# A change to a kernel

A Trainium2 kernel in raw Bass. Each change is traced through the code before it is run; then its result is given, and at the end why.

## The inputs

From the reference program:

~~~python
kernel_name = 'mk_perceiver_d1_seqx_r4_1ae3d5'
~~~

The reference program's inputs, by name, type and shape:

~~~text
x: float32 [2, 64, 256]
ctx_1024: float32 [2, 1024, 256]
L0_xattn_Wq: float32 [256, 1024]
L0_xattn_Wkv: float32 [256, 2048]
L0_xattn_null_key: float32 [64]
L0_xattn_null_value: float32 [64]
L0_xattn_Wout: float32 [1024, 256]
L0_xattn_bout: float32 [256]
L0_attn_Wq: float32 [256, 256]
L0_attn_Wk: float32 [256, 256]
L0_attn_Wv: float32 [256, 512]
L0_attn_Wg: float32 [256, 512]
L0_attn_Wgk1: float32 [256, 16]
L0_attn_Wgk2: float32 [16, 256]
L0_attn_bgk2: float32 [256]
L0_attn_Wo: float32 [512, 256]
L0_attn_g_norm_weight: float32 [128]
L0_ffn_wg: float32 [256, 8]
L0_ffn_fc1_w: float32 [8, 1024, 256]
L0_ffn_fc1_b: float32 [8, 1024]
L0_ffn_fc2_w: float32 [8, 1024, 256]
L0_ffn_fc2_b: float32 [8, 256]
L0_ffn_ln_gamma: float32 [256]
L0_ffn_ln_beta: float32 [256]
~~~

## The kernel

This version passes the check below. Parts that the changes do not touch are left out, as marked.

~~~python
from contextlib import ExitStack
import numpy as np
import concourse.bass as bass
from concourse import mybir
F32 = mybir.dt.float32
F32R = mybir.dt.float32r
BF16 = mybir.dt.bfloat16
F16 = mybir.dt.float16
U32 = mybir.dt.uint32
ALU = mybir.AluOpType
ACT = mybir.ActivationFunctionType
AX = mybir.AxisListType
P = 128
B, S, D = 2, 64, 256
NK = 1024
H, DH = 16, 64
INNER = H * DH
DC = D // P
CK = 256
NC = NK // CK
KT = CK // P
G = 2
HG = H // G
PG = HG // 2
NPAIR = H // 2
PK = PG // KT
LH, LDK, LDV, LR = 4, 64, 128, 16
UNIT = 1024.0
SCORE_SCALE = DH ** -0.5 / UNIT ** 2
LEVELS = [32, 16, 8, 4, 2, 1]
# ... lines 31 to 37 left out
LN_EPS = 1e-5
GATE_EPS = 1.1920929e-07
assert B * S == P and CAP <= SLOTS
C_EYE, C_ONES, C_STRICT, C_IOTA8, C_FIRST, C_MASK, C_DECAY, C_SLOT = 0, 128, 256, 384, 392, 400, 784, 1552
C_WIDTH = C_SLOT + E * SLOTS
def shape_constants():
    c = np.zeros((P, C_WIDTH), np.float32)
    t = np.arange(P)
    c[:, C_EYE:C_EYE + P] = np.eye(P)
    c[:, C_STRICT:C_STRICT + P] = t[:, None] < t[None, :]
    c[:, C_ONES:C_ONES + P] = 1.0
    c[:, C_IOTA8:C_IOTA8 + E] = np.arange(E)
    c[:, C_FIRST:C_FIRST + E] = np.arange(E) * SLOTS + 1
    for n, half in enumerate(LEVELS):
        block, right = t // (2 * half), t // half % 2 == 1
        edge = block * 2 * half + half
        cols = t[right]
        same = block[:, None] == block[None, cols]
        c[:, C_MASK + n * 64:C_MASK + (n + 1) * 64] = same & ~right[:, None]
        u, at = t[:, None], t[None, :]
        in_right = (u >= edge[None, :]) & (u <= at)
        in_left = (u > at) & (u < edge[None, :])
        c[:, C_DECAY + n * P:C_DECAY + (n + 1) * P] = np.where(right[None, :], in_right, in_left)
    c[:, C_SLOT:] = np.arange(1, E * SLOTS + 1)
    return c
def block_kernel(nc, a, out):
    with ExitStack() as whole:
        def sem(name):
            return whole.enter_context(nc.semaphore(name))
        def alloc(stack, name, shape, dt=F32):
            return stack.enter_context(nc.sbuf_tensor(name, shape, dt))
        ps = whole.enter_context(nc.psum_tensor("ps", [P, 8, 512], F32))
        def keep(name, shape, dt=F32):
            return alloc(whole, name, shape, dt)
        const = keep("const", [P, C_WIDTH])
        eye = const[:, C_EYE:C_EYE + P]
# ... lines 74 to 82 left out
        x0 = keep("x0", [P, D])
        x1 = keep("x1", [P, D + E])
        x2 = keep("x2", [P, D])
        xn = keep("xn", [P, D])
        xnT = keep("xnT", [P, DC, P])
        bout = keep("bout", [P, D])
# ... lines 89 to 91 left out
        stat = keep("stat", [P, 4, 16])
# ... lines 93 to 99 left out
        w_gk1 = keep("w_gk1", [P, DC, LR])
        w_gk2 = keep("w_gk2", [32, LH * LDK])
        w_route = keep("w_route", [P, DC, E])
# ... lines 103 to 113 stand in the diff
        ctx_h = alloc(attn_a, "ctx_h", [P, 2, KT, D], F32R)
        ctx_l = alloc(attn_a, "ctx_l", [P, 2, KT, D], F32R)
# ... lines 116 to 133 stand in the diff
        share = ex_sum[:].rearrange("p h b s -> p (h b s)").rearrange("p (g x j t) -> p g x j t", g=G, x=2, j=PG)[:, :, 0]
        attn_b.close()
        attn_a.close()
# ... lines 137 to 179 left out
        hT = alloc(moe, "hT", [P, 2, FC, 2, SLOTS])
        ysb = alloc(moe, "ysb", [P, 2, D])
# ... lines 182 to 189 stand in the diff
        ld_wk = [sem(f"ld_wk{i}") for i in range(G * KT)]
        ld_ctx = [sem(f"ld_ctx{n}") for n in range(B * NC)]
        ld_ctxT = [sem(f"ld_ctxT{n}") for n in range(B * NC)]
        ld_null = sem("ld_null")
        ld_null_v = sem("ld_null_v")
# ... lines 195 to 201 left out
        var_ready = sem("var_ready")
        rstd_ready = sem("rstd_ready")
        xn_ready = sem("xn_ready")
        xnT_psum = sem("xnT_psum")
# ... lines 206 to 219 stand in the diff
        first_high = sem("first_high")
        first_ready = sem("first_ready")
        ctx_high = sem("ctx_high")
# ... lines 223 to 230 left out
        esum_ready = sem("esum_ready")
# ... lines 232 to 235 left out
        share_ready = sem("share_ready")
# ... lines 237 to 301 left out
        units = [(b, c, g) for b in range(B) for c in range(NC) for g in range(G)]
        NU = len(units)
        STEPS = NU * KT
        AHEAD = KT + 1
# ... lines 306 to 319 stand in the diff
            def load_ctxT(n):
                if n >= 2:
                    if n == 2:
# ... lines 323 to 371 stand in the diff
                half = SLOTS * (e % 2)
                sp.dma_start(b2[half:half + SLOTS, e // 2, :],
                             a["b2"][e:e + 1, :].broadcast_to([SLOTS, D])).then_inc(ld_small, 16)
            load_ctxT(3)
            sp.dma_start(w_v[:], a["Wkv"][:, INNER:2 * INNER].rearrange("(c p) n -> p c n", p=P)).then_inc(ld_wv, 16)
            sp.dma_start(w_out[:], chunked("Wout")).then_inc(ld_wv, 16)
            load_ctx(3)
            load_ctxT(4)
            sp.dma_start(w_lq[:], chunked("lWq")).then_inc(ld_lin, 16)
            sp.dma_start(w_lk[:], chunked("lWk")).then_inc(ld_lin, 16)
            sp.dma_start(w_lv[:], chunked("lWv")).then_inc(ld_lin, 16)
            sp.dma_start(w_lg[:], chunked("lWg")).then_inc(ld_lin, 16)
            sp.dma_start(w_lo[:, :, 0:D], chunked("lWo")).then_inc(ld_lin, 16)
            sp.dma_start(w_loT[:], chunked("lWoT")).then_inc(ld_lin, 16)
            sp.dma_start(w_gk1[:], chunked("Wgk1")).then_inc(ld_lin, 16)
            sp.dma_start(w_gk2[0:LR + 1], a["Wgk2b"]).then_inc(ld_lin, 16)
            sp.dma_start(w_route[:], chunked("wg")).then_inc(ld_lin, 16)
# ... lines 389 to 392 left out
            for e in range(E):
                if e == 0:
                    sp.wait_ge(ctx_ready, B * NC)
                    sp.wait_ge(ctxT_ready, B * NC - 1)
                if e == 1:
                    sp.wait_ge(k_psum, STEPS)
                if e == 2:
                    sp.wait_ge(mix_done, STEPS)
                    sp.wait_ge(esum_ready, STEPS)
# ... lines 402 to 409 left out
        def _(pool):
            nc.gpsimd.memset(warmer[:], 0.5).then_inc(warmer_ready, 1)
            nc.gpsimd.memset(minus_half[:], -0.5).then_inc(half_ready, 1)
# ... lines 413 to 421 stand in the diff
            def low_ctx(n):
                pool.wait_ge(ctx_high, n + 1)
                low_part(ctx_l[:, n % 2], stage_n[:, n % 2], ctx_h[:, n % 2]).then_inc(ctx_ready, 1)
            for n in range(3):
# ... lines 426 to 450 stand in the diff
                    pool.wait_ge(wo_psum, 1)
                    nc.gpsimd.memset(lowT[:], 1.0).then_inc(zero_ready, 1)
                    nc.gpsimd.memset(lqT[:], 0.0).then_inc(zero_ready, 1)
                if n == 1:
                    pool.wait_ge(lk_ready, 1)
                    for pair, first, last in ((1, 0, 4), (0, 4, NL), (1, 4, NL)):
                        pool.wait_ge(dec_copy, 1 if first == 0 else 2)
                        dec = decay_p1[:] if first == 0 else decay_rest[:, pair]
                        nc.gpsimd.tensor_tensor(kx[:, pair, first:last], dec,
                                                lkT[:, pair].unsqueeze(1).broadcast_to([P, last - first, P]),
                                                ALU.mult).then_inc(kx_pool, 1)
                    pool.wait_ge(ms_ready, 1)
                    nc.gpsimd.tensor_tensor(lstat[:, 2], lstat[:, 1], minus_half[:], ALU.pow).then_inc(lr_ready, 1)
                if n == 2:
                    pool.wait_ge(xn_ready, 3)
                    low_part(xn_l[:], xn[:], xn_h[:]).then_inc(xn_split, 1)
                    nc.gpsimd.memset(hT[:].rearrange("p n c e s -> p (n c e) s")[:, :, CAP:SLOTS], 0.0).then_inc(zero_ready, 1)
            pool.wait_ge(var_ready, 4)
            nc.gpsimd.tensor_tensor(stat[:, 3, 9:10], stat[:, 3, 8:9], minus_half[:, 0:1], ALU.pow).then_inc(rstd_ready, 1)
        @block.scalar
        def _(act):
            seq = [0]
            def link(ins):
                seq[0] += 1
                ins.then_inc(act_seq, 1)
                act.wait_ge(act_seq, seq[0])
            def copy(dst, src, done):
# ... lines 478 to 484 stand in the diff
                if u >= 2:
                    act.wait_ge(s_psum, KT * (u - 1))
                full = ps[:, K_BANK + kp % 2]
                nc.scalar.activation(full, full, ACT.Tanh).then_inc(k_tanh, 1)
                act.wait_ge(k_tanh, kp + 1)
                for r in range(2):
                    rows = slice(64 * r, 64 * r + 64)
# ... lines 492 to 514 stand in the diff
                r = s % NE
                if s >= NE:
                    act.wait_ge(mix_done, s - NE + 1)
                full = ps[:, S_BANK + s % 2]
                nc.scalar.activation(ex_h[:, r], full, ACT.Exp, scale=SCORE_SCALE)
# ... lines 520 to 531 stand in the diff
                for half in range(DC):
                    copy(mixT[:, half, HG * g:HG * (g + 1), B - 1, :],
                         ps[:, mix_bank(half, g)].rearrange("p (h q) -> p h q", q=S), mixT_last)
            act.wait_ge(xnT_psum, 2)
            copy(xnT[:], ps[:, 0, 0:DC * P].rearrange("p (c t) -> p c t", c=DC), xnT_ready)
# ... lines 537 to 542 left out
            def decay_exp(dst, bank, done):
                nc.scalar.activation(dst, ps[:, bank], ACT.Exp, scale=1.0 / GATE_NORM).then_inc(done, 1)
# ... lines 545 to 577 left out
            for n in range(E // 2):
# ... lines 579 to 586 left out
                for half in range(2):
# ... lines 588 to 590 left out
                    nc.scalar.activation(ht[:, 4 * half:4 * half + 4], hu[:, 4 * half:4 * half + 4], ACT.Tanh,
                                         scale=0.5).then_inc(ht_ready, 1)
# ... lines 593 to 596 left out
        def _(dve):
            V = nc.vector
            seq = [0]
            def link(ins):
                seq[0] += 1
                ins.then_inc(dve_seq, 1)
                dve.wait_ge(dve_seq, seq[0])
            def norm_stats(n, src):
                link(V.bn_stats(stat[:, n, 0:6], src))
                link(V.bn_aggr(stat[:, n, 6:8], stat[:, n, 0:6]))
                V.tensor_scalar(stat[:, n, 8:9], stat[:, n, 7:8], LN_EPS, None, ALU.add).then_inc(var_ready, 1)
            def normalise(n, dst, src):
                dve.wait_ge(rstd_ready, n + 1)
                return V.tensor_scalar(dst, src, stat[:, n, 6:7], stat[:, n, 9:10], ALU.subtract, ALU.mult)
# ... lines 611 to 617 stand in the diff
                if n >= 2:
                    dve.wait_ge(k_psum, G * KT * (n - 1))
                V.tensor_copy(ctxT_h[:, n % 2], stage_t[:, n % 2]).then_inc(ctxT_high, 1)
            def high_ctx(n):
                dve.wait_ge(ld_ctx[n], 16)
# ... lines 623 to 635 stand in the diff
                    mine, other = slice(64 * r, 64 * r + 64), slice(64 - 64 * r, 128 - 64 * r)
                    dve.wait_ge(k_high, 2 * kp + r + 1)
                    V.scalar_tensor_tensor(out=keys[other, u % 2, PK * i:PK * (i + 1), r],
                                           in0=ps[mine, K_BANK + kp % 2].rearrange("p (j n) -> p j n", j=PK), scalar=UNIT,
                                           in1=keys[mine, u % 2, PK * i:PK * (i + 1), r], op0=ALU.mult,
                                           op1=ALU.subtract).then_inc(k_ready, 1)
            def evacuate(u):
                b, c, g = units[u]
                dve.wait_ge(mix_done, KT * (u + 1))
                for half in range(DC):
                    V.tensor_copy(mixT[:, half, HG * g:HG * (g + 1), b, :],
                                  ps[:, mix_bank(half, g)].rearrange("p (h q) -> p h q", q=S)).then_inc(mixT_ready, 1)
# ... lines 648 to 687 stand in the diff
                for s in range(KT * u, KT * (u + 1)):
                    low_exponentials(s)
                    add_to_sum(s)
                for kp in range(KT * u + AHEAD, min(KT * (u + 1) + AHEAD, STEPS)):
# ... lines 692 to 697 stand in the diff
                    evacuate(u - 2)
            dve.wait_ge(ld_small, 16 * (5 + E))
# ... lines 700 to 712 stand in the diff
            norm_stats(1, ps[:, 2, 0:D])
# ... lines 714 to 720 stand in the diff
                                   in1=w_route[:], op0=ALU.mult, op1=ALU.add).then_inc(w_rc_ready, 1)
            queries = ps[:, 1, 0:2 * P].rearrange("p (j t) -> p j t", j=2)
            def scaled_queries(r):
                rows = slice(64 * r, 64 * r + 64)
                V.tensor_scalar(lqT[rows, :, r, :], queries[rows], LDK ** -0.5, None, ALU.mult).then_inc(qk_ready, 1)
            dve.wait_ge(gln_ready, 1)
            V.scalar_tensor_tensor(out=gate[:, 3], in0=ps[:, 3, D:2 * D], scalar=0.0, in1=gate[:, 2], op0=ALU.min,
                                   op1=ALU.subtract).then_inc(g_ready, 1)
# ... lines 729 to 732 left out
            V.tensor_scalar(x1[:, D:D + E], ps[:, 0, 0:E], stat[:, 1, 8:9], stat[:, 1, 9:10], ALU.mult,
                            ALU.mult).then_inc(x1_ready, 1)
# ... lines 735 to 754 left out
            for n, half in enumerate(LEVELS):
                dve.wait_ge(lev_psum, 1 + n // 2)
                at = 256 * (n % 2)
                src = ps[:, (1, 6, 7)[n // 2], at:at + 256].rearrange("p (h m l) -> p h m l", h=LH, l=half)
# ... lines 759 to 793 left out
            for k in range(2):
                ins = V.scalar_tensor_tensor(out=picked[:, k], in0=kept[:, k], scalar=1.0, in1=place[:, k],
                                             op0=ALU.mult, op1=ALU.mult, accum_out=slot[:, k:k + 1])
            link(ins)
            def one_hot(cols):
                link(V.tensor_scalar(onehot[:, cols], slot_no[:, cols], slot[:, 0:1], None, ALU.is_equal))
                V.scalar_tensor_tensor(out=onehot[:, cols], in0=slot_no[:, cols], scalar=slot[:, 1:2],
                                       in1=onehot[:, cols].bitcast(F32), op0=ALU.is_equal, op1=ALU.add).then_inc(oh_ready, 1)
            one_hot(slice(0, P))
            V.tensor_tensor(x2[:], ps[:, 4, 0:D], beta[:], ALU.add).then_inc(x2_ready, 1)
# ... lines 804 to 812 left out
            def gated_one_hot():
                for k in range(2):
                    ins = V.tensor_scalar(gated[:, k], slot_no, slot[:, k:k + 1], gates[:, k:k + 1], ALU.is_equal,
# ... lines 816 to 822 stand in the diff
                    dve.wait_ge(hidT_psum, 2 * n + half + 1)
                    if n >= 1:
                        dve.wait_ge(hT_ready, 2 * (n - 1) + half + 1)
                    bias = b1[:, 2 * n:2 * n + 2, chunks].rearrange("p e c -> p c e").unsqueeze(3)
                    V.tensor_tensor(hu[:, chunks],
                                    ps[:, 6 + half].rearrange("p (c e s) -> p c e s", c=4, e=2)[:, :, :, 0:CAP],
                                    bias.broadcast_to([P, 4, 2, CAP]), ALU.add).then_inc(hu_ready, 1)
                for half in range(2):
# ... lines 831 to 834 left out
                    V.scalar_tensor_tensor(out=hT[:, n % 2, chunks, :, 0:CAP], in0=ht[:, chunks], scalar=1.0,
                                           in1=hu[:, chunks], op0=ALU.add, op1=ALU.mult).then_inc(hT_ready, 1)
# ... lines 837 to 860 left out
        def _(pe):
            MM = nc.tensor.matmul
            def warm(n, bank):
                for _ in range(n):
                    MM(ps[:, bank], warmer[:, 0:P], warmer[:], start=True, stop=True)
            def transpose_xn(n):
# ... lines 867 to 869 left out
                last.then_inc(xnT_psum, 1)
# ... lines 871 to 875 left out
            def project_keys(kp):
                u, i = divmod(kp, KT)
                b, c, g = units[u]
                n = b * NC + c
                if n == 0:
                    pe.wait_ge(first_ready, 1)
                else:
                    pe.wait_ge(ctxT_ready, n)
                pe.wait_ge(wk_ready[KT * g + i], 1)
# ... lines 885 to 894 stand in the diff
                u, t = divmod(s, KT)
# ... lines 896 to 902 stand in the diff
                for j in range(PG):
                    for r in range(2):
                        for part in range(2):
                            last = MM(ps[:, S_BANK + s % 2, (2 * j + r) * S:(2 * j + r + 1) * S],
                                      keys[:, u % 2, j, r, t * P:(t + 1) * P],
                                      q_two[:, g, r, part, j, b * S:(b + 1) * S], start=part == 0, stop=part == 1)
                last.then_inc(s_psum, 1)
            def weighted_sum(s):
                u, t = divmod(s, KT)
                b, c, g = units[u]
                n = b * NC + c
                pe.wait_ge(el_ready, s + 1)
                pe.wait_ge(ctx_ready, n + 1)
                if b == 1 and c == 0 and t == 0:
                    pe.wait_ge(mixT_ready, DC * (g + 1))
                for half in range(DC):
                    cols = slice(half * P, (half + 1) * P)
                    last = split_product(ps[:, mix_bank(half, g)], [x[:, n % 2, t, cols] for x in (ctx_h, ctx_l)],
                                         [x[:, s % NE, :] for x in (ex_h, ex_l)], c == 0 and t == 0,
# ... lines 922 to 927 stand in the diff
                        h = HG * g + 2 * j + r
                        last = MM(ps[64 * r:64 * r + 64, den_bank(g), j * P:(j + 1) * P], ones[:, 0:DH],
                                  ex_sum[:, h].rearrange("p b q -> p (b q)"), start=True, stop=True)
                last.then_inc(den_psum, 1)
            def values(g):
# ... lines 933 to 938 stand in the diff
                            h = HG * g + 2 * j + r
                            last = MM(ps[64 * r:64 * r + 64, value_bank(g), j * P:(j + 1) * P],
                                      w_v[:, half, h * DH:(h + 1) * DH],
                                      mixT[:, half, h].rearrange("p b q -> p (b q)"), start=half == 0,
                                      stop=half == DC - 1)
                last.then_inc(o_psum, 1)
            def output(g):
                if g == 0:
                    pe.wait_ge(x0_ready, 1)
                    pe.wait_ge(mixT_last, DC)
                    MM(ps[:, 2, 0:D], eye, x0[:], start=True, stop=False)
                pe.wait_ge(o_ready, g + 1)
                for n in range(4 * g, 4 * g + 4):
# ... lines 952 to 990 stand in the diff
                    project_keys(kp)
# ... lines 992 to 999 stand in the diff
            weighted_sum(STEPS - 1)
            values(0)
# ... lines 1002 to 1005 left out
            pe.wait_ge(ld_const, 16)
# ... lines 1007 to 1012 left out
            pe.wait_ge(xnT_ready, 2)
# ... lines 1014 to 1044 left out
            def level(pair, n):
                half, at = LEVELS[n], 256 * (n % 2) + 128 * pair
# ... lines 1047 to 1169 left out
            turn(3)
            down(2)
            down(3)
# ... lines 1173 to 1179 stand in the diff
}
def kernel(**inputs):
    import concourse.bacc as _bacc
    from concourse.bass_utils import run_bass_kernel_spmd as _run
# ... lines 1184 to 1200 stand in the diff
        feed[f"in_{name}"] = x = np.ascontiguousarray(x)
        a[name] = nc.dram_tensor(f"in_{name}", x.shape, mybir.dt.from_np(x.dtype), kind="ExternalInput").ap()
    out = nc.dram_tensor("out_x", (P, D), F32, kind="ExternalOutput").ap()
# ... lines 1204 to 1206 left out
~~~

## The check

Each version is built for the chip and then run in the instruction-level simulator with its race detector on. The run must end, and the outputs must be finite and agree with the reference within bounds. A version can fail by a data race, a semaphore race, a deadlock, NaN or inf, wrong values, a read of memory that it has not written, or a refusal by the build. The simulator fills memory that was never written with NaN and refuses most reads of bytes that still belong to an earlier tile.

## Change 1, to the kernel above

~~~diff
--- before.py
+++ after.py
@@ -103,11 +103,11 @@
         b1 = keep("b1", [P, E, FC])
         b2 = keep("b2", [P, E // 2, D])
         attn_a = ExitStack()
-        w_k_stage = alloc(attn_a, "w_k_stage", [P, G, DC, INNER // G])
+        w_k_stage = alloc(attn_a, "w_k_stage", [P, G * KT, DC, PK * P])
         stage_t = alloc(attn_a, "stage_t", [P, 2, DC, CK])
         stage_n = alloc(attn_a, "stage_n", [P, 2, KT, D])
-        w_k_h = alloc(attn_a, "w_k_h", [P, G, DC, INNER // G], F32R)
-        w_k_l = alloc(attn_a, "w_k_l", [P, G, DC, INNER // G], F32R)
+        w_k_h = alloc(attn_a, "w_k_h", [P, G * KT, DC, PK * P], F32R)
+        w_k_l = alloc(attn_a, "w_k_l", [P, G * KT, DC, PK * P], F32R)
         ctxT_h = alloc(attn_a, "ctxT_h", [P, 2, DC, CK], F32R)
         ctxT_l = alloc(attn_a, "ctxT_l", [P, 2, DC, CK], F32R)
         keys = alloc(attn_a, "keys", [P, 2, PG, 2, CK], F16)
@@ -116,18 +116,18 @@
         NE = 4
         ex_h = alloc(attn_a, "ex_h", [P, NE, 512], F32R)
         ex_l = alloc(attn_a, "ex_l", [P, NE, 512], F32R)
-        q_split = alloc(attn_a, "q_split", [P, G, 2, PG, P], F16)
         q_two = alloc(attn_a, "q_two", [P, G, 2, 2, PG, P], F16)
-        null_k = alloc(attn_a, "null_k", [P, P])
-        null_kt = alloc(attn_a, "null_kt", [P, P])
-        qT = alloc(attn_a, "qT", [P, NPAIR, P])
-        alloc(attn_a, "rest_of_seven_experts", [P, 5888])
+        null_k = alloc(attn_a, "null_k", [P, DH])
+        null_kt = alloc(attn_a, "null_kt", [P, DH])
+        null_two = alloc(attn_a, "null_two", [P, DH], F16)
+        queries = alloc(attn_a, "queries", [P, H, 2, DH])
+        alloc(attn_a, "rest_of_seven_experts", [P, 5984])
         attn_b = ExitStack()
         w_v = alloc(attn_b, "w_v", [P, DC, INNER])
         w_out = alloc(attn_b, "w_out", [P, FC, D])
         mixT = alloc(attn_b, "mixT", [P, DC, H, B, S])
         ex_sum = alloc(attn_b, "ex_sum", [P, H, B, S])
-        w_q = mixT[:, 0].rearrange("p h b s -> p (h b s)").rearrange("p (c n) -> p c n", c=DC)
+        w_q = mixT[:, 0].rearrange("p h b s -> p (h b s)").rearrange("p (g c n) -> p g c n", g=G, c=DC)
         null_v = alloc(attn_b, "null_v", [P, 1])
         null_ex = alloc(attn_b, "null_ex", [P, NPAIR, P])
         mixedT = alloc(attn_b, "mixedT", [P, FC, P])
@@ -182,8 +182,6 @@
         ld_x = sem("ld_x")
         ld_eye = sem("ld_eye")
         ld_const = sem("ld_const")
-        null_sums = sem("null_sums")
-        null_values = sem("null_values")
         half_ready = sem("half_ready")
         warmer_ready = sem("warmer_ready")
         ld_wq = [sem(f"ld_wq{half}") for half in range(2)]
@@ -206,14 +204,15 @@
         xnT_ready = sem("xnT_ready")
         zero_ready = sem("zero_ready")
         q_high = sem("q_high")
-        q_low = sem("q_low")
+        q_ready = sem("q_ready")
         q_psum = sem("q_psum")
         q_tanh = sem("q_tanh")
-        ld_q = [sem(f"ld_q{g}") for g in range(G)]
+        qT_psum = sem("qT_psum")
         nk_tanh = sem("nk_tanh")
+        nk_ready = sem("nk_ready")
         null_psum = sem("null_psum")
         null_ready = sem("null_ready")
-        wk_high = sem("wk_high")
+        wk_high = [sem(f"wk_high{i}") for i in range(G * KT)]
         wk_ready = [sem(f"wk_ready{i}") for i in range(G * KT)]
         ctxT_high = sem("ctxT_high")
         ctxT_ready = sem("ctxT_ready")
@@ -306,14 +305,16 @@
         def mix_bank(half, g):
             return 2 * half + g
         K_BANK, S_BANK = 4, 6
-        NULL_BANK = (3, 0)
+        NULL_BANK = 5
+        Q_BANK = (1, 0, 2, 3)
+        SPREAD_BANK = (6, 7, 1, 0)
         Y_BANK = (2, 5)
         def den_bank(g):
             return (4, 6)[g]
         def value_bank(g):
             return (5, 7)[g]
         def w_k_piece(w, i):
-            return w[:, i // KT, :, (i % KT) * PK * P:(i % KT + 1) * PK * P]
+            return w[:, i]
         block = whole.enter_context(nc.Block())
         @block.sync
         def _(sp):
@@ -323,49 +324,33 @@
                         sp.wait_ge(first_ready, 1)
                     else:
                         sp.wait_ge(ctxT_ready, n - 2)
-                cols = slice(n * CK, (n + 1) * CK)
-                sp.dma_start(stage_t[:, n % 2], a["ctxT"][:, cols].rearrange("(c p) n -> p c n", p=P)).then_inc(ld_ctxT[n], 16)
+                sp.dma_start(stage_t[:, n % 2], a["ctxT"][n]).then_inc(ld_ctxT[n], 16)
             def load_ctx(n):
                 if n >= 2:
                     sp.wait_ge(ctx_ready, n - 1)
-                rows = slice(n * CK, (n + 1) * CK)
-                sp.dma_start(stage_n[:, n % 2], a["ctx"][rows].rearrange("(t p) d -> p t d", p=P)).then_inc(ld_ctx[n], 16)
-            def load_wk(i):
-                sp.dma_start(w_k_piece(w_k_stage, i),
-                             a["Wkv"][:, i * PK * P:(i + 1) * PK * P].rearrange("(c p) n -> p c n", p=P)).then_inc(ld_wk[i], 16)
+                sp.dma_start(stage_n[:, n % 2], a["ctx"][n]).then_inc(ld_ctx[n], 16)
             def chunked(name, p=P):
                 return a[name].rearrange("(c p) n -> p c n", p=p)
             def in_each_row(name):
                 return a[name].rearrange("(o d) -> o d", o=1).broadcast_to([P, a[name].shape[0]])
             sp.dma_start(x0[:], a["x"]).then_inc(ld_x, 16)
-            sp.dma_start(const[:, 0:C_STRICT], a["const"][:, 0:C_STRICT]).then_inc(ld_eye, 16)
-            load_wk(0)
+            sp.dma_start(w_q[:, 0], a["Wq"][0]).then_inc(ld_wq[0], 16)
+            sp.dma_start(w_k_piece(w_k_stage, 0), a["Wk"][0]).then_inc(ld_wk[0], 16)
             load_ctxT(0)
-            for half in range(2):
-                cols = slice(half * 512, (half + 1) * 512)
-                sp.dma_start(w_q[:, :, cols], chunked("Wq")[:, :, cols]).then_inc(ld_wq[half], 16)
-            load_wk(1)
+            sp.dma_start(w_q[:, 1], a["Wq"][1]).then_inc(ld_wq[1], 16)
+            for i in range(1, G * KT):
+                sp.dma_start(w_k_piece(w_k_stage, i), a["Wk"][i]).then_inc(ld_wk[i], 16)
+            load_ctxT(1)
+            load_ctx(0)
             sp.dma_start(null_k[:], a["null_k"]).then_inc(ld_null, 16)
             sp.dma_start(null_v[:], a["null_v"]).then_inc(ld_null_v, 16)
-            load_wk(2)
-            load_wk(3)
-            load_ctx(0)
-            load_ctxT(1)
             load_ctx(1)
-            sp.dma_start(const[:, C_STRICT:], a["const"][:, C_STRICT:]).then_inc(ld_const, 16)
+            sp.dma_start(const[:, C_ONES:], a["const"]).then_inc(ld_const, 16)
             sp.dma_start(bout[:], in_each_row("bout")).then_inc(ld_small, 16)
             sp.dma_start(gamma[:], in_each_row("gamma")).then_inc(ld_small, 16)
             sp.dma_start(beta[:], in_each_row("beta")).then_inc(ld_small, 16)
             sp.dma_start(gnorm[:], in_each_row("gnorm")).then_inc(ld_small, 16)
             sp.dma_start(b1[:], a["b1"]).then_inc(ld_small, 16)
-            def spread_queries(g):
-                sp.wait_ge(q_low, g + 1)
-                for r in range(2):
-                    for half in range(2):
-                        sp.dma_start(q_two[64 * half:64 * half + 64, g, r],
-                                     q_split[64 * r:64 * r + 64, g]).then_inc(ld_q[g], 16)
-            spread_queries(0)
-            spread_queries(1)
             load_ctxT(2)
             load_ctx(2)
             for e in range(E):
@@ -413,9 +398,17 @@
             pool.wait_ge(half_ready, 1)
             def low_part(dst, full, high):
                 return nc.gpsimd.tensor_tensor(dst, full, high.bitcast(F32), ALU.subtract)
-            def low_wk(i):
-                pool.wait_ge(wk_high, i + 1)
+            def split_wk(i):
+                pool.wait_ge(ld_wk[i], 16)
+                nc.gpsimd.tensor_copy(w_k_piece(w_k_h, i), w_k_piece(w_k_stage, i)).then_inc(wk_high[i], 1)
+                pool.wait_ge(wk_high[i], 1)
                 low_part(w_k_piece(w_k_l, i), w_k_piece(w_k_stage, i), w_k_piece(w_k_h, i)).then_inc(wk_ready[i], 1)
+            def high_ctxT(n):
+                pool.wait_ge(ld_ctxT[n], 16)
+                nc.gpsimd.tensor_copy(ctxT_h[:, n % 2], stage_t[:, n % 2]).then_inc(ctxT_high, 1)
+            def high_ctx(n):
+                pool.wait_ge(ld_ctx[n], 16)
+                nc.gpsimd.tensor_copy(ctx_h[:, n % 2], stage_n[:, n % 2]).then_inc(ctx_high, 1)
             def low_ctxT(n):
                 pool.wait_ge(ctxT_high, n)
                 low_part(ctxT_l[:, n % 2], stage_t[:, n % 2], ctxT_h[:, n % 2]).then_inc(ctxT_ready, 1)
@@ -426,25 +419,17 @@
                 pool.wait_ge(var_ready, n + 1)
                 nc.gpsimd.tensor_tensor(stat[:, n, 9:10], stat[:, n, 8:9], minus_half[:, 0:1], ALU.pow).then_inc(rstd_ready, 1)
                 if n == 0:
-                    nc.gpsimd.memset(ex_sum[:], 0.0).then_inc(zero_ready, 1)
-                    low_wk(2)
-                    low_wk(3)
+                    split_wk(1)
+                    split_wk(2)
+                    split_wk(3)
+                    high_ctxT(1)
                     low_ctxT(1)
-                    pool.wait_ge(zero_ready, 1)
-                    pool.wait_ge(ctxT_ready, 1)
-                    pool.wait_ge(null_ready, 2)
-                    for r in range(2):
-                        row = slice(64 * r, 64 * r + 1)
-                        heads = ex_sum[row].rearrange("p (j r) b q -> p r j (b q)", r=2)[:, r]
-                        nc.gpsimd.tensor_copy(heads, null_ex[row]).then_inc(null_sums, 1)
-                    pool.wait_ge(null_sums, 2)
+                    high_ctx(0)
                     low_ctx(0)
                     for n in range(1, B * NC):
                         if n + 1 < B * NC:
                             low_ctxT(n + 1)
                         low_ctx(n)
-                    pool.wait_ge(ld_null_v, 16)
-                    nc.gpsimd.tensor_scalar(null_ex[:], null_ex[:], null_v[:], None, ALU.mult).then_inc(null_values, 1)
                     pool.wait_ge(ld_const, 16)
                     nc.gpsimd.tensor_copy(strict_b[:], strict).then_inc(triangle_ready, 1)
                     nc.gpsimd.tensor_copy(ones_b[:], ones).then_inc(triangle_ready, 1)
@@ -478,7 +463,18 @@
                 nc.scalar.activation(dst, src, ACT.Copy).then_inc(done, 1)
             def split_wk(i):
                 act.wait_ge(ld_wk[i], 16)
-                copy(w_k_piece(w_k_h, i), w_k_piece(w_k_stage, i), wk_high)
+                copy(w_k_piece(w_k_h, i), w_k_piece(w_k_stage, i), wk_high[i])
+            def query_tanh(m):
+                act.wait_ge(q_psum, m + 1)
+                src = ps[:, Q_BANK[m], 0:CK].rearrange("p (h d) -> p h d", d=DH)
+                nc.scalar.activation(queries[:, 4 * m:4 * m + 4], src.unsqueeze(2).broadcast_to([P, 4, 2, DH]), ACT.Tanh,
+                                     scale=stat[:, 0, 9:10]).then_inc(q_tanh, 1)
+            def high_queries(m):
+                act.wait_ge(qT_psum, m + 1)
+                g, j = m // 2, 2 * (m % 2)
+                nc.scalar.activation(q_two[:, g, :, 0, j:j + 2, :].rearrange("p r j t -> p r (j t)"),
+                                     ps[:, SPREAD_BANK[m]].rearrange("p (r n) -> p r n", r=2), ACT.Copy,
+                                     scale=UNIT).then_inc(q_high, 1)
             def keys_tanh(kp):
                 u, i = divmod(kp, KT)
                 act.wait_ge(k_psum, kp + 1)
@@ -492,23 +488,15 @@
                     nc.scalar.activation(keys[rows, u % 2, PK * i:PK * (i + 1), r],
                                          full[rows].rearrange("p (j n) -> p j n", j=PK), ACT.Copy,
                                          scale=UNIT).then_inc(k_high, 1)
+            nc.scalar.dma_start(eye, a["eye"]).then_inc(ld_eye, 16)
             split_wk(0)
-            act.wait_ge(ld_ctxT[0], 16)
-            copy(ctxT_h[:, 0], stage_t[:, 0], first_high)
-            split_wk(1)
-            act.wait_ge(ld_null, 16)
-            nc.scalar.activation(null_kt[:], null_k[:], ACT.Tanh).then_inc(nk_tanh, 1)
+            act.wait_ge(rstd_ready, 1)
+            for m in range(4):
+                query_tanh(m)
             keys_tanh(0)
-            for j in range(2):
-                act.wait_ge(q_psum, j + 1)
-                src = ps[:, 1 + j].rearrange("p (j t) -> p j t", t=P)
-                nc.scalar.activation(qT[:, 4 * j:4 * j + 4], src, ACT.Tanh).then_inc(q_tanh, 1)
-                split_wk(2 + j)
             keys_tanh(1)
-            for j in range(2):
-                act.wait_ge(null_psum, j + 1)
-                nc.scalar.activation(null_ex[:, 4 * j:4 * j + 4], ps[:, NULL_BANK[j]].rearrange("p (j t) -> p j t", t=P),
-                                     ACT.Exp, scale=DH ** -0.5).then_inc(null_ready, 1)
+            high_queries(2)
+            high_queries(3)
             keys_tanh(2)
             def exponentials(s):
                 act.wait_ge(s_psum, s + 1)
@@ -520,12 +508,20 @@
                 nc.scalar.activation(full, full, ACT.Exp, scale=SCORE_SCALE).then_inc(e_ready, 1)
             for s in range(KT):
                 exponentials(s)
+            for s in range(KT):
                 keys_tanh(s + AHEAD)
             for u in range(1, NU):
                 for s in range(KT * u, KT * (u + 1)):
                     exponentials(s)
+                if u == 4:
+                    act.wait_ge(ld_null, 16)
+                    nc.scalar.activation(null_kt[:], null_k[:], ACT.Tanh).then_inc(nk_tanh, 1)
                 for kp in range(KT * u + AHEAD, min(KT * (u + 1) + AHEAD, STEPS)):
                     keys_tanh(kp)
+            for g in range(G):
+                act.wait_ge(null_psum, g + 1)
+                nc.scalar.activation(null_ex[:, PG * g:PG * (g + 1)], ps[:, NULL_BANK].rearrange("p (j t) -> p j t", t=P),
+                                     ACT.Exp, scale=SCORE_SCALE).then_inc(null_ready, 1)
             act.preload_act_table_set("natural_log_exp_and_others")
             for g in range(G):
                 act.wait_ge(mix_done, STEPS - (G - 1 - g) * KT)
@@ -611,7 +607,7 @@
             def low_part(dst, full, high):
                 return V.tensor_tensor(dst, full, high.bitcast(F32), ALU.subtract)
             def split_wk(i):
-                dve.wait_ge(wk_high, i + 1)
+                dve.wait_ge(wk_high[i], 1)
                 low_part(w_k_piece(w_k_l, i), w_k_piece(w_k_stage, i), w_k_piece(w_k_h, i)).then_inc(wk_ready[i], 1)
             def high_ctxT(n):
                 dve.wait_ge(ld_ctxT[n], 16)
@@ -623,13 +619,18 @@
                 if n >= 2:
                     dve.wait_ge(mix_done, G * KT * (n - 1))
                 V.tensor_copy(ctx_h[:, n % 2], stage_n[:, n % 2]).then_inc(ctx_high, 1)
-            def split_queries(g):
-                dve.wait_ge(q_tanh, g + 1)
-                full = qT[:, PG * g:PG * (g + 1)]
-                V.tensor_scalar(q_split[:, g, 0], full, UNIT, None, ALU.mult).then_inc(q_high, 1)
-                dve.wait_ge(q_high, g + 1)
-                V.scalar_tensor_tensor(out=q_split[:, g, 1], in0=full, scalar=UNIT, in1=q_split[:, g, 0], op0=ALU.mult,
-                                       op1=ALU.subtract).then_inc(q_low, 1)
+            def high_queries(m):
+                dve.wait_ge(qT_psum, m + 1)
+                g, j = m // 2, 2 * (m % 2)
+                link(V.tensor_scalar(q_two[:, g, :, 0, j:j + 2, :].rearrange("p r j t -> p r (j t)"),
+                                     ps[:, SPREAD_BANK[m]].rearrange("p (r n) -> p r n", r=2), UNIT, None, ALU.mult))
+            def low_queries(m):
+                if m >= 2:
+                    dve.wait_ge(q_high, m - 1)
+                g, j = m // 2, 2 * (m % 2)
+                high, low = [q_two[:, g, :, part, j:j + 2, :].rearrange("p r j t -> p r (j t)") for part in range(2)]
+                V.scalar_tensor_tensor(out=low, in0=ps[:, SPREAD_BANK[m]].rearrange("p (r n) -> p r n", r=2),
+                                       scalar=UNIT, in1=high, op0=ALU.mult, op1=ALU.subtract).then_inc(q_ready, 1)
             def low_keys(kp):
                 u, i = divmod(kp, KT)
                 for r in range(2):
@@ -648,40 +649,42 @@
             def add_to_sum(s):
                 b, c, g = units[s // KT]
                 total = ex_sum[:, HG * g:HG * (g + 1), b, :]
-                if s == 0:
-                    dve.wait_ge(null_sums, 2)
+                src = ps[:, S_BANK + s % 2].rearrange("p (h q) -> p h q", q=S)
+                if c == 0 and s % KT == 0:
+                    V.tensor_copy(total, src).then_inc(esum_ready, 1)
                 else:
                     dve.wait_ge(esum_ready, s)
-                V.tensor_tensor(total, total, ps[:, S_BANK + s % 2].rearrange("p (h q) -> p h q", q=S),
-                                ALU.add).then_inc(esum_ready, 1)
+                    V.tensor_tensor(total, total, src, ALU.add).then_inc(esum_ready, 1)
             dve.wait_ge(ld_x, 16)
-            norm_stats(0, x0[:])
-            normalise(0, xn[:], x0[:]).then_inc(xn_ready, 1)
+            link(V.bn_stats(stat[:, 0, 0:6], x0[:]))
+            link(V.bn_aggr(stat[:, 0, 6:8], stat[:, 0, 0:6]))
+            V.tensor_scalar(xn[:], x0[:], stat[:, 0, 6:7], None, ALU.subtract).then_inc(xn_ready, 1)
+            V.tensor_scalar(stat[:, 0, 8:9], stat[:, 0, 7:8], LN_EPS, None, ALU.add).then_inc(var_ready, 1)
+            dve.wait_ge(xnT_psum, 1)
+            V.tensor_copy(xnT[:], ps[:, 0, 0:DC * P].rearrange("p (c t) -> p c t", c=DC)).then_inc(xnT_ready, 1)
             split_wk(0)
+            dve.wait_ge(ld_ctxT[0], 16)
+            V.tensor_copy(ctxT_h[:, 0], stage_t[:, 0]).then_inc(first_high, 1)
             dve.wait_ge(first_high, 1)
             low_part(ctxT_l[:, 0], stage_t[:, 0], ctxT_h[:, 0]).then_inc(first_ready, 1)
-            dve.wait_ge(xnT_psum, 1)
-            V.tensor_copy(xnT[:], ps[:, 0, 0:DC * P].rearrange("p (c t) -> p c t", c=DC)).then_inc(xnT_ready, 1)
-            split_wk(1)
-            split_queries(0)
-            high_ctxT(1)
-            low_keys(0)
-            split_queries(1)
-            low_keys(1)
-            high_ctx(0)
+            for m in range(2):
+                high_queries(m)
+                low_queries(m)
+                low_keys(m)
+            low_queries(2)
+            low_queries(3)
+            low_keys(2)
             def low_exponentials(s):
                 r = s % NE
                 dve.wait_ge(e_ready, s + 1)
                 if s >= NE:
                     dve.wait_ge(mix_done, s - NE + 1)
                 low_part(ex_l[:, r], ps[:, S_BANK + s % 2], ex_h[:, r]).then_inc(el_ready, 1)
-            low_exponentials(0)
-            low_keys(2)
-            low_keys(3)
-            low_exponentials(1)
-            add_to_sum(0)
-            add_to_sum(1)
-            low_keys(4)
+            for s in range(KT):
+                low_exponentials(s)
+                add_to_sum(s)
+            for s in range(KT):
+                low_keys(s + AHEAD)
             for u in range(1, NU):
                 b, c, g = units[u]
                 n = b * NC + c
@@ -692,6 +695,11 @@
                     low_keys(kp)
                     if g == G - 1 and n + 2 < B * NC and kp == KT * u + AHEAD:
                         high_ctxT(n + 2)
+                if u == 4:
+                    dve.wait_ge(nk_tanh, 1)
+                    link(V.tensor_scalar(null_two[:], null_kt[:], UNIT, None, ALU.mult))
+                    V.scalar_tensor_tensor(out=null_two[DH:P], in0=null_kt[DH:P], scalar=UNIT, in1=null_two[DH:P],
+                                           op0=ALU.mult, op1=ALU.subtract).then_inc(nk_ready, 1)
                 if g == G - 1 and n + 1 < B * NC:
                     high_ctx(n + 1)
                 if u >= 2 and units[u - 2][1] == NC - 1:
@@ -700,13 +708,17 @@
             V.tensor_tensor(x0[:], x0[:], bout[:], ALU.add).then_inc(x0_ready, 1)
             for g in range(G):
                 dve.wait_ge(den_psum, g + 1)
-                V.reciprocal(share[:, g], ps[:, den_bank(g)].rearrange("p (j t) -> p j t", t=P)).then_inc(share_ready, 1)
-            dve.wait_ge(null_values, 1)
+                dve.wait_ge(null_ready, g + 1)
+                link(V.tensor_tensor(share[:, g], ps[:, den_bank(g)].rearrange("p (j t) -> p j t", t=P),
+                                     null_ex[:, PG * g:PG * (g + 1)], ALU.add))
+                V.reciprocal(share[:, g], share[:, g]).then_inc(share_ready, 1)
+            dve.wait_ge(ld_null_v, 16)
             for g in range(G):
                 mine = mixedT[:, PG * g:PG * (g + 1)]
                 dve.wait_ge(o_psum, g + 1)
-                link(V.tensor_tensor(mine, ps[:, value_bank(g)].rearrange("p (j t) -> p j t", t=P),
-                                     null_ex[:, PG * g:PG * (g + 1)], ALU.add))
+                link(V.scalar_tensor_tensor(out=mine, in0=null_ex[:, PG * g:PG * (g + 1)], scalar=null_v[:],
+                                            in1=ps[:, value_bank(g)].rearrange("p (j t) -> p j t", t=P), op0=ALU.mult,
+                                            op1=ALU.add))
                 dve.wait_ge(share_ready, g + 1)
                 V.tensor_tensor(mine, mine, share[:, g], ALU.mult).then_inc(o_ready, 1)
             dve.wait_ge(wo_psum, 1)
@@ -714,7 +726,7 @@
             normalise(1, xn[:], ps[:, 2, 0:D]).then_inc(xn_ready, 1)
             V.tensor_copy(x1[:, 0:D], ps[:, 2, 0:D]).then_inc(x1_ready, 1)
             dve.wait_ge(low_psum, 1)
-            dve.wait_ge(zero_ready, 3)
+            dve.wait_ge(zero_ready, 2)
             V.tensor_copy(lowT[0:LR], ps[0:LR, 3, 0:P]).then_inc(low_ready, 1)
             dve.wait_ge(colsum_psum, 1)
             V.scalar_tensor_tensor(out=w_rc[:], in0=ps[:, 4, 0:E].unsqueeze(1).broadcast_to([P, DC, E]), scalar=-1.0 / D,
@@ -816,7 +828,7 @@
                                           ALU.mult)
                 link(ins)
                 V.tensor_tensor(gated[:, 0], gated[:, 0], gated[:, 1], ALU.add).then_inc(gated_ready, 1)
-            dve.wait_ge(zero_ready, 4)
+            dve.wait_ge(zero_ready, 3)
             def bias_and_silu(n):
                 for half in range(2):
                     chunks = slice(4 * half, 4 * half + 4)
@@ -885,10 +897,10 @@
                 if kp >= 2:
                     pe.wait_ge(k_ready, 2 * (kp - 1))
                 for j in range(PK):
-                    cols = slice((PK * i + j) * P, (PK * i + j + 1) * P)
+                    cols = slice(j * P, (j + 1) * P)
                     for d in range(DC):
                         last = split_product(ps[:, K_BANK + kp % 2, j * CK:(j + 1) * CK],
-                                             [w[:, g, d, cols] for w in (w_k_h, w_k_l)],
+                                             [w[:, KT * g + i, d, cols] for w in (w_k_h, w_k_l)],
                                              [x[:, n % 2, d, :] for x in (ctxT_h, ctxT_l)], d == 0, d == DC - 1)
                 last.then_inc(k_psum, 1)
             def scores(s):
@@ -896,7 +908,7 @@
                 b, c, g = units[u]
                 pe.wait_ge(k_ready, 2 * KT * (u + 1))
                 if u < G:
-                    pe.wait_ge(ld_q[g], 64)
+                    pe.wait_ge(q_ready, 2 * g + 2)
                 if s >= 2:
                     pe.wait_ge(el_ready, s - 1)
                     pe.wait_ge(esum_ready, s - 1)
@@ -922,6 +934,7 @@
                                          c == NC - 1 and t == KT - 1)
                 last.then_inc(mix_done, 1)
             def denominators(g):
+                pe.wait_ge(ld_const, 16)
                 pe.wait_ge(esum_ready, STEPS - (G - 1 - g) * KT)
                 for j in range(PG):
                     for r in range(2):
@@ -933,6 +946,7 @@
                 pe.wait_ge(mixT_ready, G * DC)
                 pe.wait_ge(mixT_last, DC * (g + 1))
                 pe.wait_ge(ld_wv, 32)
+                pe.wait_ge(null_ready, 2)
                 for j in range(PG):
                     for half in range(DC):
                         for r in range(2):
@@ -952,39 +966,52 @@
                     last = MM(ps[:, 2, 0:D], mixedT[:, n], w_out[:, n], start=False, stop=n == FC - 1)
                 if g == G - 1:
                     last.then_inc(wo_psum, 1)
+            def project_queries(g):
+                pe.wait_ge(ld_wq[g], 16)
+                for half in range(2):
+                    cols = slice(half * CK, (half + 1) * CK)
+                    for c in range(DC):
+                        last = MM(ps[:, Q_BANK[2 * g + half], 0:CK], xnT[:, c], w_q[:, g, c, cols], start=c == 0, stop=c == DC - 1)
+                    last.then_inc(q_psum, 1)
+            def spread_queries(m):
+                pe.wait_ge(q_tanh, m + 1)
+                for k in range(4):
+                    at = 2 * (k % 2) + k // 2
+                    last = nc.tensor.transpose(ps[:, SPREAD_BANK[m], at * P:(at + 1) * P],
+                                               queries[:, 4 * m + k].rearrange("p o d -> p (o d)"), eye)
+                last.then_inc(qT_psum, 1)
+            def null_scores(g):
+                pe.wait_ge(nk_ready, 1)
+                if g:
+                    pe.wait_ge(null_ready, g)
+                for part in range(2):
+                    for r in range(2):
+                        last = MM(ps[64 * r:64 * r + 64, NULL_BANK], null_two[:],
+                                  q_two[:, g, r, part].rearrange("p j t -> p (j t)"), start=part == 0, stop=part == 1)
+                last.then_inc(null_psum, 1)
             pe.wait_ge(warmer_ready, 1)
-            warm(8, 7)
+            warm(7, 7)
             pe.wait_ge(ld_eye, 16)
             transpose_xn(0)
             warm(2, 7)
+            pe.wait_ge(xnT_ready, 1)
+            project_queries(0)
+            project_queries(1)
             project_keys(0)
-            pe.wait_ge(xnT_ready, 1)
-            for j in range(NPAIR):
-                if j % 4 == 0:
-                    pe.wait_ge(ld_wq[j // 4], 16)
-                for c in range(DC):
-                    last = MM(ps[:, 1 + j // 4, (j % 4) * P:(j % 4 + 1) * P], w_q[:, c, j * P:(j + 1) * P],
-                              xnT[:, c], start=c == 0, stop=c == DC - 1)
-                if j % 4 == 3:
-                    last.then_inc(q_psum, 1)
+            spread_queries(0)
+            spread_queries(1)
             project_keys(1)
-            pe.wait_ge(q_tanh, 2)
-            pe.wait_ge(nk_tanh, 1)
-            for j in range(2):
-                MM(ps[:, NULL_BANK[j]], null_kt[:], qT[:, 4 * j:4 * j + 4].rearrange("p j t -> p (j t)"), start=True,
-                   stop=True).then_inc(null_psum, 1)
+            spread_queries(2)
+            spread_queries(3)
             project_keys(2)
             for s in range(KT):
                 scores(s)
+            for s in range(KT):
                 project_keys(s + AHEAD)
-            scores(2)
-            pe.wait_ge(null_ready, 2)
-            weighted_sum(0)
-            scores(3)
-            project_keys(5)
-            project_keys(6)
-            weighted_sum(1)
-            for u in range(2, NU):
+            pe.wait_ge(q_ready, 4)
+            for s in range(KT):
+                weighted_sum(s)
+            for u in range(1, NU):
                 for s in range(KT * u, KT * (u + 1)):
                     scores(s)
                 for kp in range(KT * u + AHEAD, min(KT * (u + 1) + AHEAD, STEPS)):
@@ -992,8 +1019,16 @@
                 if u == NU - 1:
                     pe.wait_ge(k_ready, 2 * STEPS)
                     denominators(0)
-                for s in range(KT * (u - 1), KT * u):
-                    weighted_sum(s)
+                    null_scores(0)
+                if u == 1:
+                    weighted_sum(KT)
+                elif u == 2:
+                    weighted_sum(KT + 1)
+                else:
+                    for s in range(KT * (u - 1), KT * u):
+                        weighted_sum(s)
+                        if s == KT * (NU - 1) - 1:
+                            null_scores(1)
             weighted_sum(STEPS - 2)
             pe.wait_ge(e_ready, STEPS)
             denominators(1)
@@ -1173,7 +1208,7 @@
             combine(2)
             combine(3)
 _PLAIN = {
-    "Wq": "L0_xattn_Wq", "Wkv": "L0_xattn_Wkv", "Wout": "L0_xattn_Wout", "bout": "L0_xattn_bout",
+    "Wkv": "L0_xattn_Wkv", "Wout": "L0_xattn_Wout", "bout": "L0_xattn_bout",
     "lWq": "L0_attn_Wq", "lWk": "L0_attn_Wk", "lWv": "L0_attn_Wv", "lWg": "L0_attn_Wg", "lWo": "L0_attn_Wo",
     "Wgk1": "L0_attn_Wgk1", "gnorm": "L0_attn_g_norm_weight", "wg": "L0_ffn_wg", "fc2": "L0_ffn_fc2_w",
     "b2": "L0_ffn_fc2_b", "gamma": "L0_ffn_ln_gamma", "beta": "L0_ffn_ln_beta",
@@ -1184,17 +1219,20 @@
     v = {k: np.ascontiguousarray(x) for k, x in inputs.items()}
     arrays = {short: v[name] for short, name in _PLAIN.items()}
     arrays["x"] = v["x"].reshape(P, D)
-    arrays["ctx"] = v["ctx_1024"].reshape(B * NK, D)
-    arrays["ctxT"] = arrays["ctx"].T
+    ctx = v["ctx_1024"].reshape(B * NC, KT, P, D)
+    arrays["ctx"] = ctx.transpose(0, 2, 1, 3)
+    arrays["ctxT"] = ctx.reshape(B * NC, CK, DC, P).transpose(0, 3, 2, 1)
+    arrays["Wq"] = v["L0_xattn_Wq"].reshape(DC, P, G, INNER // G).transpose(2, 1, 0, 3)
+    arrays["Wk"] = v["L0_xattn_Wkv"][:, :INNER].reshape(DC, P, G * KT, PK * P).transpose(2, 1, 0, 3)
     arrays["lWoT"] = v["L0_attn_Wo"].T
     arrays["Wgk2b"] = np.concatenate([v["L0_attn_Wgk2"], v["L0_attn_bgk2"][None, :]])
     arrays["fc1T"] = v["L0_ffn_fc1_w"].transpose(0, 2, 1)
     arrays["b1"] = v["L0_ffn_fc1_b"].reshape(E, FC, P).transpose(2, 0, 1)
-    null_k = np.zeros((P, P), np.float32)
-    for r in range(2):
-        null_k[DH * r:DH * (r + 1), DH * r:DH * (r + 1)] = v["L0_xattn_null_key"][:, None]
+    null_k = np.empty((P, DH), np.float32)
+    null_k[:] = np.tile(v["L0_xattn_null_key"], 2)[:, None]
     arrays["null_k"], arrays["null_v"] = null_k, np.tile(v["L0_xattn_null_value"], 2)[:, None]
-    arrays["const"] = shape_constants()
+    const = shape_constants()
+    arrays["eye"], arrays["const"] = const[:, C_EYE:C_EYE + P], const[:, C_ONES:]
     nc = _bacc.Bacc("TRN2", target_bir_lowering=False, num_devices=1)
     feed, a = {}, {}
     for name, x in arrays.items():
~~~

### Trace

1. Hunks in order.
   - SBUF: `w_k_*` reshaped to [P,4,2,256]; `q_split` and `qT` dropped; `null_k`/`null_kt` narrowed; `null_two` and `queries` added; filler 5888→5984; `w_q` view regrouped.
   - Semaphores: null_sums, null_values, q_low and ld_q go; q_ready, qT_psum and nk_ready come; wk_high becomes a list.
   - Banks: NULL_BANK 5, Q_BANK, SPREAD_BANK.
   - SP: host-packed loads, eye moved to the ACT queue, query spreading removed.
   - Pool: splits w_k 1..3, ctxT 1 and ctx 0; null work and `memset(ex_sum)` removed.
   - ACT: query tanh, half of the high queries, null tanh and exp.
   - DVE: centring without rstd, high/low queries, `add_to_sum` starts by copy, null added after the sums; zero_ready counts drop.
   - PE: new query projection, transposes, null scores, new order of weighted sums.
   - Host: ctx, ctxT, Wq, Wk, eye, const.

2. Space. Removed: 4096 (q_split) + 512 + 512 + 4096 (qT) = 9216 B. Added: 256 + 256 + 128 + 8192 = 8832 B. The difference of 384 B is 96 floats, which is exactly the filler's growth. The total is unchanged.

3. Host layouts. `ctx` (8,2,128,256) transposed to (8,P,KT,D) puts token t·128+p at [p,t], as the old rearrange did. `ctxT` becomes (8,P,DC,CK), Wk (4,P,2,256), Wq (2,P,2,512). Each matches its destination, and `w[:, KT * g + i, d, cols]` with cols of width 128 matches piece i. Const from column 128 fills `const[:, C_ONES:]`. `ones` now arrives under ld_const, and `denominators` gained that wait.

4. Query mathematics. `xn` is only centred; the product is [token, 256 columns], so rstd is per partition and `scale=stat[:, 0, 9:10]` applies it before tanh, after `rstd_ready` 1. The Trainium skill allows a [128,1] pointer as ACTIVATE scale. `queries[:,h]` holds each head twice, so the transpose gives d on both partition halves. For k=0..3, `at` = 0,2,1,3, that is r·2+j with r=k%2. Head 4m+k gives j=2(m%2)+k//2, matching the slice `j:j+2`. All 16 heads and both parts are filled.

5. Does a bank get overwritten early? Bank 0 holds xnT; PE waits `xnT_ready` 1 before project_queries. Spread m=0,1 use 6,7; m=2 uses bank 1 after q_tanh 3, m=3 bank 0 after q_tanh 4, and the tanhs that read those banks were the first and second. `scores(0)`, `scores(1)` wait q_ready 2, so banks 6 and 7 are consumed. `weighted_sum(0)` writes banks 0 and 2 after `pe.wait_ge(q_ready, 4)`. ACT reading bank 0 for m=3 while DVE reads bank 1 for m=2 is two banks. No collision.

6. Start-up progress. DVE copies xnT, splits w_k 0 and ctxT 0, and only then waits for qT_psum. PE projects queries, runs keys 0, spreads 0 and 1, runs keys 1, spreads 2 and 3, then keys 2 (needs k_ready 2 from `low_keys(0)`). ACT does four tanhs, keys 0, keys 1, high 2, high 3, keys 2. DVE's low_queries(2) waits q_high 1, which ACT reaches after keys 1, already projected. Every wait points backwards.

7. Is `ctx_high` a semaphore race? Pool's `high_ctx(0)` and DVE's `high_ctx(1)` both increment it, and Pool waits for 1. DVE's copy at u=1 has no mix_done wait. It follows `low_keys(5)`, though, which needs project_keys(5). On PE that comes after `weighted_sum(0)`, whose `ctx_ready` 1 follows Pool's wait and low_ctx(0). The chain orders DVE's increment after Pool's wait.

8. `ctxT_high` likewise: DVE's `high_ctxT(2)` follows low_keys(5), and project_keys(5) waits `ctxT_ready` 1, which Pool posts after its wait. `wk_high[i]` has one producer for each i.

9. Main loop. PE does weighted sums 0,1 before u=1, then 2 at u=1, 3 at u=2, 4 and 5 at u=3, up to 28 and 29 at u=15, then 30 and 31. None is skipped. exponentials(7) needs mix_done 4, given at u=2; exponentials(8) needs 5, given at u=3. high_ctx(2) at u=3 needs mix_done 4, also met. evacuate(6) at u=8 needs 14, and PE at u=7 finishes sum 13. No cycle.

10. `add_to_sum`: copies at s=0, 2, 16 and 18 cover all four (g,b) regions before any add, so removing the memset leaves nothing unwritten. zero_ready now counts lowT 1, lqT 2, hT 3; the waits of 2 and 3 match.

11. Null path. At u=4 ACT and then DVE make `null_two`: rows 0–63 high, 64–127 the remainder of the same key. Against q duplicated on both halves, high plus low parts give 1024²·q·k, which SCORE_SCALE undoes. Both r groups open in bank 5 at once, but on quadrants 0–1 and 2–3; the Trainium skill's PSUM page makes groups in different quadrants independent.

12. Bank 5 lifetime. `null_scores(0)` follows k_ready 64, so keys 31 is read out. `null_scores(1)` waits null_ready 1. Can ACT get there? exponentials(31) needs s_psum 32 and mix_done 28, both earlier on PE. `values(0)` in bank 5 waits null_ready 2. This closes in both directions.

13. `share` adds null_ex to the denominator under null_ready, with `link` before the reciprocal; the numerator adds null_ex·null_v after ld_null_v. The DVE instructions take one PSUM tensor each.

14. Expert loads over attn_a: q_two and null_two are now read by null_scores late. `sp.wait_ge(mix_done, STEPS)` follows weighted_sum(31), issued after null_scores(1), and the skill says matmuls complete in program order. null_k and queries finish through nk_ready and q_ready. The rest of that load loop and the later overlays are left out.

15. Name clash: DVE's local `queries = ps[:, 1, ...]` is local to the DVE function; the new buffer is used in the ACT and PE functions only. It does not bind there.

16. Forecast: no fault stands. The riskiest new access is Pool's `ctx_h` copy sharing `ctx_high` with DVE, closed by `pe.wait_ge(ctx_ready, n + 1)` in weighted_sum(0) ahead of project_keys(5). A pass is expected.

Verdict before the run: it passes the check (chance of passing: 87 in 100).

### Result

The version passed the check. It also gave the right result on a Trainium2 chip.

## Why change 1 passed

A near version failed with a semaphore race:

~~~text
SemaphoreRace: Activation (I-241) increments semaphore 149:q_high from 2 to 3 and is not ordered after DVE (I-673)'s wait for it >= 1, which can be met by DVE (I-671) (incremented it to 1) and also by this update: on hardware the wait may pass after either.
~~~

From that version to this one:

~~~diff
--- before.py
+++ after.py
@@ -623,9 +623,9 @@
                 dve.wait_ge(qT_psum, m + 1)
                 g, j = m // 2, 2 * (m % 2)
-                V.tensor_scalar(q_two[:, g, :, 0, j:j + 2, :].rearrange("p r j t -> p r (j t)"),
-                                ps[:, SPREAD_BANK[m]].rearrange("p (r n) -> p r n", r=2), UNIT, None,
-                                ALU.mult).then_inc(q_high, 1)
+                link(V.tensor_scalar(q_two[:, g, :, 0, j:j + 2, :].rearrange("p r j t -> p r (j t)"),
+                                     ps[:, SPREAD_BANK[m]].rearrange("p (r n) -> p r n", r=2), UNIT, None, ALU.mult))
             def low_queries(m):
-                dve.wait_ge(q_high, m + 1)
+                if m >= 2:
+                    dve.wait_ge(q_high, m - 1)
                 g, j = m // 2, 2 * (m % 2)
                 high, low = [q_two[:, g, :, part, j:j + 2, :].rearrange("p r j t -> p r (j t)") for part in range(2)]
~~~

The easiest place to break was the query split, which two engines share. `high_queries` runs on DVE for m = 0, 1 and on ACT for m = 2, 3. The rule, from the message, is that a wait which one engine's increment is meant to meet must not also be reachable by another engine's increment that is ordered neither after that wait nor after the increments that the wait counts.

In the near version both engines raised `q_high`. DVE waited for `m + 1`, so the wait for >= 1 (I-673, likely `low_queries(0)`) was meant for DVE's I-671, likely `high_queries(0)`. ACT's I-241, likely `high_queries(2)`, could meet it too. ACT needs only `qT_psum` 3 plus its own tanhs, and PE reaches spread 2 after `project_keys(1)`, which waits for no `k_ready`. Nothing in that path waits for DVE's wait or for I-671's increment.

Here DVE's two high parts go through `link(...)` on `dve_seq`, so `q_high` has one producer, ACT. `if m >= 2` with `dve.wait_ge(q_high, m - 1)` waits for 1 and 2, which ACT's two copies deliver in order. The link is still needed: the Trainium skill's VectorE page says the DRAIN does not make a same-engine read-after-write safe.

On a chip, an early pass in the near version could have let `low_queries(0)` read an unfinished high part (not run).

The trace in hindsight. The forecast was right, but the reasons covered the deciding point only in part. Step 6 used `q_high` for progress, "low_queries(2) waits q_high 1", and named ACT as the engine that reaches it, but never checked that no other engine raises it. Steps 7 and 8 put that question to `ctx_high`, `ctxT_high` and `wk_high[i]`, and their chains hold on recount. Step 16 named `ctx_high` as the riskiest access; the near run shows `q_high` was where this design broke.

The recount holds: 9216 − 8832 = 384 B, sums up to 31, `mix_done` 28 for exponentials(31), `zero_ready` 2 and 3. Step 14 rested on left-out placement and load lines; the pass settles its doubt for the simulator, and the chip's right result agrees.

To carry over. When one step's work is divided between two engines that raise the same semaphore, list each wait's possible producers and check that every later increment by the other engine is ordered after that wait or after the increments that the wait counts. If it is not, give each engine its own counter and recount the thresholds.
